# A change to a kernel

A Trainium2 kernel in raw Bass. Each change is traced through the code before it is run; then its result is given, and at the end why.

## The inputs

From the reference program:

~~~python
kernel_name = 'mk_conv_preact_d4_conv_nchw256_6ca2ab'
~~~

The reference program's inputs, by name, type and shape:

~~~text
x: float32 [8, 256, 64, 64]
L0_conv_w_cw: float32 [1, 2, 7, 7]
L0_conv_g_cw: float32 [1]
L0_conv_b_cw: float32 [1]
L0_conv_m_cw: float32 [1]
L0_conv_v_cw: float32 [1]
L0_conv_w_hc: float32 [1, 2, 7, 7]
L0_conv_g_hc: float32 [1]
L0_conv_b_hc: float32 [1]
L0_conv_m_hc: float32 [1]
L0_conv_v_hc: float32 [1]
L0_conv_w_hw: float32 [1, 2, 7, 7]
L0_conv_g_hw: float32 [1]
L0_conv_b_hw: float32 [1]
L0_conv_m_hw: float32 [1]
L0_conv_v_hw: float32 [1]
L0_conv_w1d: float32 [3, 1, 7]
L1_conv_weight: float32 [256, 256, 3, 3]
L1_conv_alphas: float32 [5]
L2_conv_W1: float32 [16, 256]
L2_conv_W2: float32 [256, 16]
L3_conv_w_qkv: float32 [256, 768]
L3_conv_b_qkv: float32 [768]
L3_conv_w_o: float32 [256, 256]
L3_conv_b_o: float32 [256]
L3_conv_rel_bias_table: float32 [225, 8]
~~~

## The kernel

This version passes the check below. Parts that the changes do not touch are left out, as marked.

~~~python
import numpy as np
import concourse.bass as bass
from concourse import mybir
from contextlib import ExitStack
NB, C, H, W = 8, 256, 64, 64
P = 128
CT = C // P
HW = H * W
CHUNK = 512
NCH = HW // CHUNK
ROWS = CHUNK // W
KS = 7
PAD = KS // 2
BAND = P + 2 * PAD
NM = 2 * KS
PT = W + 2 * PAD
PAIRS = HW // P
DJ = 5
C3 = 3
TAPS = C3 * C3
HP = H + 2
BLOCKS = (2, 4, 8, 16)
BMAX = BLOCKS[-1]
HEADS, WS, SHIFT = 8, 8, 4
DH = C // HEADS
TOK = WS * WS
NW = W // WS
GROUP = 8
HID = C // 16
EPS = 1e-5
FULL = 256.0
T_CW, T_HW, T_1D = 0, 2 * NM * BAND, 2 * NM * BAND + 2 * DJ * 2 * PT
W1D = 3 * P
T_ALL = T_1D + 3 * W1D
# ... lines 35 to 39 left out
def dwt_mean_weights(n):
    taps = np.asarray(DB8_LO, np.float32).astype(np.float64)
    flen = len(taps)
    source = np.pad(np.arange(n), flen - 1, mode="symmetric")[1:]
    count = (n + flen - 1) // 2
    u = np.zeros(n)
    for m in range(count):
        for k in range(flen):
            u[source[2 * m + k]] += taps[flen - 1 - k] / count
    return u
def build(nc, x, k_cw, k_hc, k_hw, bn, k_1d, w_conv, alphas, w1t, w2t, w_qkv, b_qkv, w_o, b_o,
          rel_t, c_gavg, c_ident, c_ind, c_ones3, c_mask, c_u, c_half, out):
    fp32, fp16 = mybir.dt.float32, mybir.dt.float16
    ALU, ACT, AX = mybir.AluOpType, mybir.ActivationFunctionType, mybir.AxisListType
    ABSMAX = bass.bass_isa.ReduceOp.absmax
    u_sum = float(dwt_mean_weights(W).sum())
    V, S, T, G = nc.vector, nc.scalar, nc.tensor, nc.gpsimd
    ctx = ExitStack()
    with ctx:
        def sb(name, shape, dt=fp32):
            return ctx.enter_context(nc.sbuf_tensor(name, shape, dt))
        def ps(name, shape):
            return ctx.enter_context(nc.psum_tensor(name, shape, fp32))
        def sem(name):
            s = ctx.enter_context(nc.semaphore(name))
            sems.append(s)
            return s
        sems = []
        X = sb("X", [P, CT, HW])
        g_raw = sb("g_raw", [P, CT * 2 * HP * HP], fp16)
        Gn = g_raw[:, 0:CT * HW * 2].bitcast(fp32).rearrange("p (t n) -> p t n", t=CT)
        halves = g_raw[:, :].rearrange("p (l t r c) -> p l t r c", l=2, t=CT, r=HP)
        cw_hi = sb("cw_hi", [P, CT, TAPS, C], fp16)
        cw_lo = sb("cw_lo", [P, CT, TAPS, C], fp16)
        qkv_hi = sb("qkv_hi", [P, CT, 3 * C], fp16)
        qkv_lo = sb("qkv_lo", [P, CT, 3 * C], fp16)
        wo = sb("wo", [P, CT, C])
        ind = sb("ind", [P, HW], fp16)
        toep = sb("toep", [P, 2, NM, BAND])
        t_hw = sb("t_hw", [P, 2 * DJ, 2, W])
        t_1d = sb("t_1d", [P, 3, W1D])
        bias = sb("bias", [P, 4, 2, CT, TOK])
        ident = sb("ident", [P, P])
        gavg = sb("gavg", [P, P])
        ones3 = sb("ones3", [3, P], fp16)
        ones256 = sb("ones256", [P, 1])
        zrow = sb("zrow", [1, 2 * P + 2 * PAD])
        uw = sb("uw", [P, W])
        half = sb("half", [P, 2])
        neg_half = sb("neg_half", [P, CT])
        bnp = sb("bnp", [P, 4, 3])
        bn_s = sb("bn_s", [P, 3])
        bn_b = sb("bn_b", [P, 3])
        w1 = sb("w1", [P, CT, HID])
        w2 = sb("w2", [HID, C])
        bq = sb("bq", [P, 6])
        bo = sb("bo", [P, CT])
        bvo = sb("bvo", [P, CT])
        q_scale = sb("q_scale", [P, 2])
        q_bias = sb("q_bias", [P, CT, 2])
        gm = sb("gm", [P, 8])
        conv_inv, qkv_inv = gm[:, 6:7], gm[:, 7:8]
        raw = sb("raw", [P, CT, 4, W])
        Z = sb("Z", [P, CT, 2, 2, PT])
        Z3 = sb("Z3", [P, 2, PAIRS + DJ - 1])
        ytj = sb("ytj", [P, 2 * C])
        yt = ytj[0:W, :].rearrange("p (m c) -> p m c", m=2)
        junk = (raw[:, :, :, :].rearrange("p a b c -> p (a b c)"), ytj[:, :])
        s12 = sb("s12", [P, CT, 2, W])
        s3 = sb("s3", [P, PAIRS])
        s3t = sb("s3t", [PAIRS, 3, P], fp16)
        ab = sb("ab", [P, CT, P])
        ab_hi = sb("ab_hi", [P, C], fp16)
# ... lines 113 to 130 left out
        alpha, beta, a3, b3, beta_o = (wch[:, i, :] for i in range(1, 6))
        tmp = sb("tmp", [P, 4, CHUNK])
        srow = tmp[0:3, :, :].rearrange("p a b -> p (a b)").bitcast(fp16)
        tok = sb("tok", [P, CT, CHUNK])
        tok_hi = sb("tok_hi", [P, CT, CHUNK], fp16)
# ... lines 136 to 148 left out
        F = ps("F", [P, 2, CHUNK])
        QP = ps("QP", [P, CHUNK])
        SP = ps("SP", [P, 2, CHUNK])
        PTR = ps("PTR", [P, CHUNK])
        O = ps("O", [P, 2, CHUNK])
        scratch_t = nc.dram_tensor("scratch_t", (P, T_ALL), fp32)
        scratch_x = nc.dram_tensor("scratch_x", (NB, C, HW), fp32)
        scratch_w = nc.dram_tensor("scratch_w", (C, C * TAPS), fp32)
# ... lines 157 to 176 left out
        act_seq = sem("act_seq")
        pool_seq = sem("pool_seq")
        gn_stats = sem("gn_stats")
        gn_mean = sem("gn_mean")
        gn_sq = sem("gn_sq")
        gn_var = sem("gn_var")
        gn_ve = sem("gn_ve")
        gn_rstd = sem("gn_rstd")
        gn_coef = sem("gn_coef")
        g_ready = sem("g_ready")
        f_tr = sem("f_tr")
        f_max = sem("f_max")
        z_ready = sem("z_ready")
        y_done = sem("y_done")
        y_copied = sem("y_copied")
        y_tr = sem("y_tr")
        e12_ready = sem("e12_ready")
        s12_ready = sem("s12_ready")
        csum_done = sem("csum_done")
        z3_ready = sem("z3_ready")
        y3_done = sem("y3_done")
        e3_ready = sem("e3_ready")
        s3_ready = sem("s3_ready")
        s3_tr = sem("s3_tr")
        s3_split = sem("s3_split")
        srow_in = sem("srow_in")
        s3b_done = sem("s3b_done")
        s3b_used = sem("s3b_used")
        pooled_set = sem("pooled_set")
        logits_done = sem("logits_done")
        lg_ready = sem("lg_ready")
        lg_exp = sem("lg_exp")
        ab_set = sem("ab_set")
        ab_tr = sem("ab_tr")
        ab_hi_set = sem("ab_hi_set")
        ab_lo_set = sem("ab_lo_set")
        gate_done = sem("gate_done")
        gated = sem("gated")
# ... lines 215 to 252 left out
            def __init__(self, eng, s):
                self.eng, self.s, self.n = eng, s, 0
            def link(self, ins):
                self.n += 1
                ins.then_inc(self.s, 1)
                self.eng.wait_ge(self.s, self.n)
        def dram(t, offset, dims):
            return bass.AP(t.tensor if isinstance(t, bass.AP) else t, offset, dims)
        def clear_semaphores():
            with nc.Block() as block:
                @block.gpsimd
                def _(pool):
                    for s in sems:
                        pool.sem_clear(s)
        WB = X[:, :, :].rearrange("p t n -> p (t n)")[:, 0:BMAX * 2 * BMAX * TAPS]
        WR = X[:, :, :].rearrange("p t n -> p (t n)")[:, 0:CT * C * TAPS].rearrange("p (t n) -> p t n", t=CT)
        acc = Gn.rearrange("p t n -> p (t n)")[:, 0:BMAX * 2 * BMAX * TAPS]
        tc = toep[:, :, :, :].rearrange("p a b c -> p (a b c)")[:, 0:BMAX * BMAX * TAPS]
        qkv_f = Gn.rearrange("p t n -> p (t n)")[:, 0:CT * 3 * C].rearrange("p (t n) -> p t n", t=CT)
        tcr = sb("tcr", [P, BMAX * BMAX * TAPS]) if False else Gn.rearrange("p t n -> p (t n)")[:, 4608:4608 + 2304]
        zeros = Gn.rearrange("p t n -> p (t n)")[:, 0:T_ALL]
        bias_rev = tok[:, :, :].rearrange("p t n -> p (t n)")[:, 0:2 * CT * TOK].rearrange(
            "p (s t m) -> p s t m", s=2, t=CT)
        mask = tmp[:, 0, 0:4 * TOK].rearrange("p (y m) -> p y m", y=4)
        with nc.Block() as block:
            small = [(gavg[:, :], c_gavg), (ident[:, :], c_ident), (ind[:, :], c_ind), (ones3[:, :], c_ones3),
# ... lines 279 to 288 left out
            def _(sp):
                for q in range(C // BMAX):
                    sp.dma_start(WB[8 * q:8 * q + 8, :].rearrange("p (r n) -> p r n", r=BMAX),
                                 dram(w_conv, q * BMAX * C * TAPS,
                                      [[2 * BMAX * TAPS, 8], [C * TAPS, BMAX], [1, 2 * BMAX * TAPS]])
                                 ).then_inc(wconv_in, 16)
                for dst, src in small:
                    sp.dma_start(dst, src).then_inc(consts_in, 16)
                sp.wait_ge(zero_set, 1)
                sp.dma_start(scratch_t[:, :], zeros).then_inc(zero_out, 16)
                sp.wait_ge(zero_out, 16)
                n = 0
                for m, k in enumerate((k_cw, k_hc)):
                    sp.dma_start(dram(scratch_t, T_CW + m * NM * BAND, [[T_ALL + 1, P], [BAND, NM], [1, KS]]),
                                 dram(k, 0, [[0, P], [KS, NM], [1, KS]])).then_inc(bands_out, 16)
                    n += 1
                for a in range(2):
                    for b in range(2):
                        for dj in range(DJ):
                            kh = 2 * (dj - 2) + a - b + PAD
                            if 0 <= kh < KS:
                                sp.dma_start(dram(scratch_t, a * W * T_ALL + T_HW + dj * 2 * PT + b * PT,
                                                  [[T_ALL + 1, W], [DJ * 2 * PT, 2], [1, KS]]),
                                             dram(k_hw, kh * KS, [[0, W], [KS * KS, 2], [1, KS]])
                                             ).then_inc(bands_out, 16)
                                n += 1
                sp.dma_start(dram(scratch_t, T_1D + P - PAD, [[T_ALL + 1, P], [W1D, 3], [1, KS]]),
                             dram(k_1d, 0, [[0, P], [KS, 3], [1, KS]])).then_inc(bands_out, 16)
                n += 1
                sp.wait_ge(bands_out, 16 * n)
                sp.wait_ge(wcirc_set, 1)
                sp.dma_start(toep[:, :, :, :].rearrange("p a b c -> p (a b c)"),
                             scratch_t[:, T_CW:T_HW]).then_inc(bands_in, 16)
                sp.dma_start(t_hw[:, :, :, :],
                             scratch_t[:, T_HW:T_1D].rearrange("p (m a w) -> p m a w", a=2, w=PT)[:, :, :, PAD:PAD + W]
                             ).then_inc(bands_in, 16)
                sp.dma_start(t_1d[:, :, :], scratch_t[:, T_1D:T_ALL].rearrange("p (k n) -> p k n", k=3)
                             ).then_inc(bands_in, 16)
                for q in range(C // BMAX):
                    sp.dma_start(dram(scratch_w, q * BMAX * C * TAPS,
                                      [[2 * BMAX * TAPS, 8], [C * TAPS, BMAX], [1, 2 * BMAX * TAPS]]),
                                 acc[8 * q:8 * q + 8, :].rearrange("p (r n) -> p r n", r=BMAX)
                                 ).then_inc(wcirc_out, 16)
                sp.wait_ge(wcirc_out, 16 * (C // BMAX))
                sp.dma_start(WR, scratch_w[:, :].rearrange("(t p) n -> p t n", p=P)).then_inc(wrow_in, 16)
                sp.dma_start(qkv_f, w_qkv.rearrange("(t p) n -> p t n", p=P)).then_inc(wrow_in, 16)
                sp.wait_ge(bands_in, 48)
            @block.gpsimd
            def _(pool):
                seq = Chain(pool, pool_seq)
                pool.memset(zeros, 0.0).then_inc(zero_set, 1)
                pool.memset(ones256[:, :], 1.0 / C)
                pool.memset(zrow[:, :], 0.0)
                pool.memset(neg_half[:, :], -0.5)
                pool.memset(Z[:, :, :, :, :], 0.0)
                pool.memset(Z3[:, :, :], 0.0)
                n = 0
                for h in range(HEADS):
                    cg, hs, h2 = h // 4, h // 2 % 2, h % 2
                    for yq in range(WS):
                        pool.dma_start(bias_rev[64 * h2 + 8 * yq:64 * h2 + 8 * yq + 8, hs, cg, :]
                                       .rearrange("p (y x) -> p y x", y=WS),
                                       dram(rel_t, h * (2 * WS - 1) ** 2 + yq * (2 * WS - 1),
                                            [[1, WS], [2 * WS - 1, WS], [1, WS]])).then_inc(bias_rev_in, 16)
                pool.wait_ge(consts_in, 16 * len(small))
                seq.link(pool.tensor_scalar(bn_s[:, :], bnp[:, 3, :], EPS, None, ALU.add))
                seq.link(pool.memset(gm[:, 0:3], -0.5))
                seq.link(pool.tensor_tensor(bn_s[:, :], bn_s[:, :], gm[:, 0:3], ALU.pow))
                seq.link(pool.tensor_tensor(bn_s[:, :], bn_s[:, :], bnp[:, 0, :], ALU.mult))
                seq.link(pool.tensor_tensor(bn_b[:, :], bn_s[:, :], bnp[:, 2, :], ALU.mult))
                seq.link(pool.tensor_tensor(bn_b[:, :], bnp[:, 1, :], bn_b[:, :], ALU.subtract))
                pool.tensor_scalar(bn_b[:, :], bn_b[:, :], 0.5, None, ALU.mult)
                pool.tensor_scalar(bn_s[:, :], bn_s[:, :], 0.5, None, ALU.mult).then_inc(setup_bn, 1)
                for i in range(2):
                    pool.wait_ge(setup_max, i + 1)
                    pool.partition_all_reduce(gm[:, 2 + i:3 + i], gm[:, i:i + 1], P, ABSMAX).then_inc(setup_gmax, 1)
            @block.scalar
            def _(act):
                act.wait_ge(setup_exp, 1)
                S.activation(al[:, 0, :], al[:, 1, :], ACT.Exp).then_inc(act_seq, 1)
                for n in range(18):
                    act.wait_ge(setup_tr, n + 1)
                    ti, tap = n // 9, n % 9
                    if True:
                        S.activation(cw_hi[:, ti, tap, :], F[:, n % 2, 0:C], ACT.Copy).then_inc(setup_hi, 1)
            @block.vector
            def _(dve):
# ... lines 376 to 386 left out
                for n, b in enumerate(BLOCKS):
                    size = BMAX * 2 * BMAX // b * TAPS
                    rb, pc = BMAX // b, 2 * BMAX // b
                    def blocks(ap, j, lo, count):
                        v = ap.rearrange("p (R r q c) -> p R r q c", R=rb, r=b, q=pc)
                        return v[:, :, j, :, lo * TAPS:(lo + count) * TAPS]
                    def diag(ap, lo, count):
                        v = ap[:, 0:size].rearrange("p (R q c) -> p R q c", R=rb, q=pc)
                        return v[:, :, :, lo * TAPS:(lo + count) * TAPS]
                    seq.link(V.tensor_copy(diag(tc, 0, b), blocks(WB, 0, 0, b)))
                    for j in range(1, b):
# ... lines 398 to 439 left out
            def _(pe):
                pe.wait_ge(setup_scaled, 1)
                pe.wait_ge(consts_in, 16 * len(small))
                rows = WR.rearrange("p t (i k) -> p t i k", k=TAPS)
                for n in range(18):
                    ti, tap = n // 9, n % 9
                    if n >= 2:
                        pe.wait_ge(setup_lo, n - 1)
                    for to in range(CT):
                        last = T.transpose(F[:, n % 2, P * to:P * to + P], rows[:, to, P * ti:P * ti + P, tap],
                                           ident[:, :])
                    last.then_inc(setup_tr, 1)
                for co in range(CT):
                    for ci in range(CT):
                        last = T.matmul(QP[:, co:co + 1], wo[:, ci, P * co:P * co + P], bq[:, 4 + ci:5 + ci],
                                        start=(ci == 0), stop=(ci == CT - 1))
                last.then_inc(setup_tr, 1)
        FRONT = ([f"stats{i}" for i in range(4)] + ["norm0a", "norm0b", "norm0c"] + [f"reduce{i}" for i in range(8)]
                 + ["csum0", "csum1", "hwconv", "hwgate", "hwrows"] + [f"band{i}" for i in range(4)]
                 + ["bandcopy", "bandturn"] + [f"hwmean{k}" for k in range(NCH)]
                 + ["logits", "mix", "mixturn"] + [f"gate{n}" for n in range(CT * NCH + 2)]
                 + ["norm1a", "norm1b", "norm1c"] + [f"split{n}" for n in range(4)]
                 + [f"conv{n}.{i}" for n in range(CT * NCH) for i in range(6)]
                 + ["norm2a", "norm2b", "norm2c", "squeeze", "excite", "norm3a", "norm3b", "norm3c", "coefs"])
        ATT = ([f"p{i}" for i in range(8)]
               + [f"{c}{r}" for r in range(NW) for c in "CDEFGHIJKALBM"])
        FILLS = ["q0.0", "q1.0", "k0.0", "k1.0", "v0.0", "v1.0"]
        for r in range(NW):
            if r + 1 < NW:
                FILLS += [f"{c}.{r + 1}" for c in ("q0", "q1", "k0", "k1")]
            for n, c in enumerate(("v0", "p0", "v1", "p1")):
                if c[0] == "p":
                    FILLS.append(f"{c}.{r}")
                elif r + 1 < NW:
                    FILLS.append(f"{c}.{r + 1}")
        FILL = {name: n for n, name in enumerate(FILLS)}
        def weight(step):
            if step.startswith("conv"):
                return W_CONV
            if step[:4] in ("norm", "sque", "exci", "coef"):
                return W_NORM
            if step.startswith("reduce"):
                return W_RED
            return W_L0
        def merged(has_front, has_att):
            if not has_front:
                return [("att", a) for a in ATT]
            if not has_att:
                return [("front", f) for f in FRONT]
            total = sum(weight(f) for f in FRONT)
            order, done, k = [], 0.0, 0
            for f in FRONT:
                order.append(("front", f))
                done += weight(f)
                while k < len(ATT) and k < done / total * len(ATT):
                    order.append(("att", ATT[k]))
                    k += 1
            return order
        def play(order, front, att):
            for kind, name in order:
                said = next(front if kind == "front" else att)
                assert said == name, (said, name)
        def row_pieces(r):
            return [(0, WS, WS * r + SHIFT)] if r < NW - 1 else [(0, SHIFT, WS * r + SHIFT), (SHIFT, SHIFT, 0)]
        def turn(image_f, image_a, prefetch):
          has_front, has_att = image_f is not None, image_a is not None
          order = merged(has_front, has_att)
          with nc.Block() as block:
            Zv = Z[:, :, :, :, :]
            def chunk(n):
                k, t = divmod(n, CT)
                return k, t, slice(CHUNK * k, CHUNK * k + CHUNK)
            def rows_view(ap):
                return ap.rearrange("p (r c) -> p r c", c=W)
            def keyed(ap):
                return ap.rearrange("p (n m) -> p n m", m=TOK)
            @block.sync
            def _(sp):
                def front():
                    for f in FRONT:
                        if f == "hwrows":
                            sp.wait_ge(s3_split, 1)
                            for k in range(3):
                                sp.dma_start(srow[k:k + 1, :].rearrange("k (j p) -> k j p", p=P), s3t[:, k, :]
                                             ).then_inc(srow_in, 16)
                        if f.startswith("conv") and f.endswith(".5"):
                            n = int(f[4:-2]) - 2
                            if n >= 0:
                                store_x2(n)
                        if f == "norm2a":
                            store_x2(CT * NCH - 2)
                            store_x2(CT * NCH - 1)
                        if f == "norm2b" and prefetch is not None:
                            fetch(CT * NCH - 2)
                            fetch(CT * NCH - 1)
                        if f == "coefs":
                            for i in range(4):
                                sp.wait_ge(x2_stored[i], 16 * CT * NCH // 4)
                            if prefetch is not None:
                                sp.wait_ge(x_next, 16 * CT * NCH)
                        yield f
                def store_x2(n):
                    k, t, px = chunk(n)
                    sp.wait_ge(x2_set, n + 1)
                    sp.dma_start(scratch_x[bass.ds(image_f, 1), P * t:P * t + P, px].rearrange("b p n -> p (b n)"),
                                 X[:, t, px]).then_inc(x2_stored[n % 4], 16)
                    if prefetch is not None and n >= 2 and n < CT * NCH - 1:
                        fetch(n - 2)
                    if prefetch is not None and n == CT * NCH - 1:
                        fetch(n - 2)
                def fetch(n):
                    k, t, px = chunk(n)
                    sp.wait_ge(x2_stored[n % 4], 16 * (n // 4 + 1))
                    sp.wait_ge(dwt_used, n + 1)
                    sp.dma_start(X[:, t, px], x[bass.ds(prefetch, 1), P * t:P * t + P, px].rearrange("b p n -> p (b n)")
                                 ).then_inc(x_next, 16)
                def load_rows(r):
                    if r >= 2:
                        sp.wait_ge(stored[r % 2], 16 * (r // 2))
                    for i0, n, row in row_pieces(r):
                        sp.dma_start(xr[:, r % 2, :, W * i0:W * (i0 + n)],
                                     scratch_x[bass.ds(image_a, 1), :, W * row:W * (row + n)]
                                     .rearrange("b (t p) n -> p (b t) n", p=P)).then_inc(xr_in[r % 2], 16)
# ... lines 563 to 583 left out
            @block.gpsimd
            def _(pool):
                def front():
                    def rstd(n):
                        pool.wait_ge(gn_ve, n + 1)
                        G.tensor_tensor(g_r, g_ve, neg_half[:, :], ALU.pow).then_inc(gn_rstd, 1)
                    for f in FRONT:
                        if f in ("norm0b", "norm1b", "norm2b", "norm3b"):
                            rstd(int(f[4]))
                        if f.startswith("gate"):
                            n = int(f[4:]) - 1
                            if 0 <= n < CT * NCH:
                                k, t, px = chunk(n)
                                pool.wait_ge(gated, n + 1)
                                G.tensor_tensor(X[:, t, px], X[:, t, px], Gn[:, t, px], ALU.add).then_inc(x1_set, 1)
                            if n == CT * NCH:
                                pool.wait_ge(x1_set, CT * NCH)
                                for l in range(2):
                                    for t in range(CT):
                                        G.memset(halves[:, l, t, 0::HP - 1, :], 0.0)
                                        last = G.memset(halves[:, l, t, 1:HP - 1, 0::HP - 1], 0.0)
                                last.then_inc(pads_set, 1)
                        if f.startswith("conv") and f.endswith(".1"):
                            weigh_rows(int(f[4:-2]) - 1)
                        if f == "norm2a":
                            weigh_rows(CT * NCH - 1)
                        yield f
                def weigh_rows(n):
                    if n < 0:
                        return
                    k, t, px = chunk(n)
                    pool.wait_ge(x2_set, n + 1)
                    if n >= 2:
                        pool.wait_ge(dwt_used, n - 1)
                    G.tensor_tensor(rows_view(tmp[:, 2 + n % 2, :]), rows_view(X[:, t, px]),
                                    uw[:, :].unsqueeze(1).to_broadcast([P, ROWS, W]), ALU.mult).then_inc(dwt_mul, 1)
                def center(u):
                    pool.wait_ge(s_max, u + 1)
                    G.tensor_tensor(keyed(sc[:, u % 4, :]), keyed(sc[:, u % 4, :]),
                                    mx[:, u % 4, :].unsqueeze(2).to_broadcast([P, 8, TOK]),
                                    ALU.subtract).then_inc(s_sub, 1)
                def normalise(u):
                    pool.wait_ge(p_rec, u + 1)
                    G.tensor_tensor(keyed(sc[:, u % 4, :]), keyed(sc[:, u % 4, :]),
                                    rec[:, u % 4, :].unsqueeze(2).to_broadcast([P, 8, TOK]),
                                    ALU.mult).then_inc(p_norm, 1)
                def att():
                    for i in range(8):
                        yield f"p{i}"
                    for r in range(NW):
                        u = 4 * r
                        for c in "CDEFGHIJKALBM":
                            if c in "DEFG":
                                center(u + "DEFG".index(c))
                            if c in "EFGH":
                                normalise(u + "EFGH".index(c))
                            yield f"{c}{r}"
                play(order, front(), att())
            @block.scalar
            def _(act):
                def front():
                    for f in FRONT:
                        if f.startswith("reduce") and int(f[6:]) < 4:
                            q = int(f[6:])
                            act.wait_ge(gn_coef, 1)
                            for t in range(CT):
                                piece = slice(HW // 4 * q, HW // 4 * (q + 1))
                                S.activation(Gn[:, t, piece], X[:, t, piece], ACT.Identity, bias=g_b[:, t:t + 1],
                                             scale=g_r[:, t:t + 1]).then_inc(g_ready, 1)
                        if f == "hwgate":
                            act.wait_ge(y3_done, 1)
                            S.activation(s3[:, :], F[:, 1, 0:PAIRS], ACT.Tanh, bias=bn_b[:, 2:3],
                                         scale=bn_s[:, 2:3]).then_inc(e3_ready, 1)
                        if f == "bandcopy":
                            act.wait_ge(y_done, 2)
                            for m in range(2):
                                S.activation(yt[:, m, :], F[0:W, m, PAD:PAD + C], ACT.Copy).then_inc(y_copied, 1)
                        if f == "bandturn":
                            act.wait_ge(y_tr, 1)
                            for m in range(2):
                                S.activation(s12[:, :, m, :],
                                             F[:, 0, 0:4 * W].rearrange("p (t m w) -> p t m w", t=CT, m=2)[:, :, m, :],
                                             ACT.Tanh, bias=bn_b[:, m:m + 1], scale=bn_s[:, m:m + 1]
                                             ).then_inc(e12_ready, 1)
                        if f == "mix":
                            act.wait_ge(lg_ready, 1)
                            S.activation(wt[:, :, :], wt[:, :, :], ACT.Exp).then_inc(lg_exp, 1)
                        if f == "mixturn":
                            act.wait_ge(ab_tr, 1)
                            S.activation(ab_hi[:, :], F[:, 0, 0:C], ACT.Copy).then_inc(ab_hi_set, 1)
                            S.activation(w3t[:, :], F[0:3, 1, 0:C], ACT.Copy).then_inc(ab_hi_set, 1)
                        if f.startswith("split"):
                            split(int(f[5:]))
                        if f.startswith("conv") and f.endswith(".0") and int(f[4:-2]) + 4 < CT * NCH:
                            split(int(f[4:-2]) + 4)
                        if f == "excite":
                            act.wait_ge(se_z, 1)
                            S.activation(wch[:, 0, :], F[:, 1, 0:CT], ACT.Tanh, scale=0.5).then_inc(se_exp, 1)
                        yield f
                def split(n):
                    k, t, px = chunk(n)
                    if n == 0:
                        act.wait_ge(gn_coef, 2)
                        act.wait_ge(pads_set, 1)
                    if n >= 2:
                        act.wait_ge(lo_set, n - 1)
                    S.activation(tmp[:, n % 2, :], X[:, t, px], ACT.Identity, bias=g_b[:, t:t + 1],
                                 scale=g_r[:, t:t + 1]).then_inc(nrm_set, 1)
                    S.activation(halves[:, 0, t, 1 + ROWS * k:1 + ROWS * k + ROWS, 1:1 + W], rows_view(X[:, t, px]),
                                 ACT.Identity, bias=g_b[:, t:t + 1], scale=g_r[:, t:t + 1]).then_inc(hi_set, 1)
                def tokens(r, t):
                    if r:
                        act.wait_ge(tok_lo_set, CT * r)
                        act.wait_ge(qp_done, FILL[f"v1.{r - 1}"] + 1)
                    if t == 0:
                        act.wait_ge(xr_in[r % 2], 16 * (r // 2 + 1) + 16 * (r == NW - 1))
                    src = rows_view(xr[:, r % 2, t, :])
                    dst = rows_view(tok[:, t, :])
                    high = tok_hi[:, t, :].rearrange("p (w i j) -> p w i j", w=NW, i=WS)
                    kw = dict(bias=c_b3[:, t:t + 1], scale=c_a3[:, t:t + 1])
                    S.activation(dst[:, :, 0:W - SHIFT], src[:, :, SHIFT:W], ACT.Identity, **kw)
                    S.activation(dst[:, :, W - SHIFT:W], src[:, :, 0:SHIFT], ACT.Identity, **kw).then_inc(tok_set, 1)
                    act.wait_ge(tok_set, CT * r + t + 1)
                    S.activation(high, tok[:, t, :].rearrange("p (i w j) -> p w i j", w=NW, i=WS),
                                 ACT.Copy).then_inc(tok_hi_set, 1)
                def residual(r, t):
                    S.activation(xr[:, r % 2, t, :], xr[:, r % 2, t, :], ACT.Identity, bias=c_beta[:, t:t + 1],
                                 scale=c_alpha[:, t:t + 1]).then_inc(x3_set, 1)
                def evacuate(name):
                    kind, r = name.split(".")
                    r, i = int(r), int(kind[1])
                    act.wait_ge(qp_done, FILL[name] + 1)
                    if kind[0] == "q":
                        if r:
                            act.wait_ge(s_done, 4 * r)
                        by_win = QP[:, :].rearrange("p (w n) -> p w n", n=TOK)
                        for h2 in range(2):
                            last = S.activation(qbd[:, i, :, h2, :], by_win, ACT.Identity, bias=q_bias[:, i, h2:h2 + 1],
                                                scale=q_scale[:, h2:h2 + 1])
                    elif kind[0] == "k":
                        last = S.activation(kk[:, i, :], QP[:, :], ACT.Identity, bias=bq[:, 2 + i:3 + i], scale=qkv_inv)
                    else:
                        if r:
                            act.wait_ge(pv_done, 4 * r)
                        last = S.activation(vv[:, 2 * i:2 * i + 2, :].rearrange("p a c -> p (a c)"), QP[:, :],
                                            ACT.Copy, scale=qkv_inv)
                    last.then_inc(qp_read, 1)
                def exponential(u):
                    act.wait_ge(s_sub, u + 1)
                    S.activation(sc[:, u % 4, :], sc[:, u % 4, :], ACT.Exp).then_inc(p_exp, 1)
                def turned(u):
                    act.wait_ge(pt_done, u + 1)
                    if u >= 2:
                        act.wait_ge(pv_done, u - 1)
                    S.activation(prt[:, u % 2, :], PTR[:, :], ACT.Copy).then_inc(pt_read, 1)
                def att():
                    first = [lambda: tokens(0, 0), lambda: tokens(0, 1)] + [
# ... lines 741 to 747 left out
                    for r in range(NW):
                        u, more = 4 * r, r + 1 < NW
                        for c in "CDEFGHIJKALBM":
# ... lines 751 to 760 left out
                            if c == "K":
                                act.wait_ge(pv_done, u + 4)
                                if r:
                                    act.wait_ge(qp_done, FILL[f"p1.{r - 1}"] + 1)
                                for par in range(2):
                                    last = S.activation(
                                        ot[:, :, :].rearrange("p g (c w n) -> p g c w n", w=2, n=TOK)[:, :, :, par, :],
                                        O[:, par, :].rearrange("p (g c n) -> p g c n", g=CT, n=TOK), ACT.Copy)
                                last.then_inc(o_read, 1)
                            if c in "AB" and more:
# ... lines 771 to 774 left out
            def _(dve):
                seq = Chain(dve, dve_seq)
                def norm_a(n):
                    dve.wait_ge(gn_mean, n + 1)
                    seq.link(V.tensor_copy(g_mean, F[:, 0, 0:CT]))
                    seq.link(V.tensor_tensor(g_dev, mv[:, :, 0], g_mean, ALU.subtract))
                    seq.link(V.tensor_tensor(g_sq, g_dev, g_dev, ALU.mult))
                    V.tensor_tensor(g_sq, g_sq, mv[:, :, 1], ALU.add).then_inc(gn_sq, 1)
                def norm_b(n):
                    dve.wait_ge(gn_var, n + 1)
                    V.tensor_scalar(g_ve, F[:, 1, 0:CT], EPS, None, ALU.add).then_inc(gn_ve, 1)
                def norm_c(n):
                    dve.wait_ge(gn_rstd, n + 1)
                    V.scalar_tensor_tensor(g_b, g_mean, -1.0, g_r, ALU.mult, ALU.mult).then_inc(gn_coef, 1)
                def chunk_stats(n):
                    k, t, px = chunk(n)
                    return V.bn_stats(stats[:, t, k, :], X[:, t, px])
                def moments():
                    for t in range(CT):
                        last = V.bn_aggr(mv[:, t, :], stats[:, t, :, :].rearrange("p k s -> p (k s)"))
                    return last
                def reduce(i):
                    t, kind = divmod(i, 4)
                    view = X[:, t, :].rearrange("p (h w) -> p w h" if kind < 2 else "p (h w) -> p h w", w=W)
                    return V.tensor_reduce(raw[:, t, kind, :], view, AX.X, ALU.add if kind % 2 else ALU.max)
                def front():
                    for i in range(4):
# ... lines 802 to 813 left out
                    for i in range(8):
                        last = reduce(i)
                        if i == 7:
                            seq.link(last)
                        for jj in (2 * i, 2 * i + 1):
                            dve.wait_ge(f_tr, jj + 1)
                            V.tensor_reduce(Z3[:, 0, 2 + 2 * jj:4 + 2 * jj],
                                            F[:, jj % 2, :].rearrange("p (j c) -> p j c", j=2), AX.X,
                                            ALU.max).then_inc(f_max, 1)
                        yield f"reduce{i}"
                    dve.wait_ge(gn_coef, 1)
                    seq.link(V.tensor_scalar(r64[:, :], g_r, 1.0 / W, None, ALU.mult))
                    for t in range(CT):
                        V.tensor_scalar(Zv[:, t, :, 0, PAD:PAD + W], raw[:, t, 0::2, :], g_r[:, t:t + 1],
                                        g_b[:, t:t + 1], ALU.mult, ALU.add)
                        last = V.tensor_scalar(Zv[:, t, :, 1, PAD:PAD + W], raw[:, t, 1::2, :], r64[:, t:t + 1],
                                               g_b[:, t:t + 1], ALU.mult, ALU.add)
                    last.then_inc(z_ready, 1)
                    yield "csum0"
                    yield "csum1"
                    dve.wait_ge(csum_done, 1)
                    V.tensor_copy(Z3[:, 1, 2:2 + PAIRS], F[:, 0, 0:PAIRS]).then_inc(z3_ready, 1)
                    yield "hwconv"
                    dve.wait_ge(e3_ready, 1)
                    V.tensor_scalar(s3[:, :], s3[:, :], 0.5, 0.5, ALU.mult, ALU.add).then_inc(s3_ready, 1)
                    yield "hwgate"
                    dve.wait_ge(s3_tr, 1)
                    seq.link(V.tensor_copy(s3t[:, 0, :], F[0:PAIRS, 0, 0:P]))
                    V.tensor_copy(s3t[:, 2, :], s3t[:, 0, :])
                    V.tensor_tensor(s3t[:, 1, :], F[0:PAIRS, 0, 0:P], s3t[:, 0, :], ALU.subtract).then_inc(s3_split, 1)
                    yield "hwrows"
                    for i in range(4):
                        yield f"band{i}"
                    yield "bandcopy"
                    dve.wait_ge(e12_ready, 2)
                    V.tensor_scalar(s12[:, :, :, :], s12[:, :, :, :], 0.5, 0.5, ALU.mult, ALU.add).then_inc(s12_ready, 1)
                    yield "bandturn"
                    for k in range(NCH):
                        dve.wait_ge(s3b_done, k + 1)
                        if k:
# ... lines 854 to 856 left out
                        for t in range(CT):
                            last = V.tensor_tensor_reduce(out=junk[t], in0=F[:, k % 2, :], in1=Gn[:, t, chunk(2 * k)[2]],
                                                          scale=1.0, scalar=0.0, op0=ALU.mult, op1=ALU.add,
                                                          accum_out=part[:, t, k:k + 1])
                        last.then_inc(s3b_used, 1)
                        yield f"hwmean{k}"
                    dve.wait_ge(s3b_used, NCH)
                    dve.wait_ge(s12_ready, 1)
                    for t in range(CT):
                        V.tensor_tensor_reduce(out=junk[t][:, 0:2 * W].rearrange("p (m w) -> p m w", m=2),
                                               in0=s12[:, t, :, :], in1=Zv[:, t, :, 1, PAD:PAD + W], scale=1.0,
                                               scalar=0.0, op0=ALU.mult, op1=ALU.add, accum_out=sm[:, 0, t:t + 1])
                    seq.link(V.reduce_sum(sm[:, 1, :], part[:, :, :], AX.X))
                    seq.link(V.tensor_scalar(sm[:, 1, :], sm[:, 1, :], 1.0 / (3 * HW), None, ALU.mult))
# ... lines 871 to 894 left out
                    for n in range(CT * NCH + 2):
                        if n < CT * NCH:
                            k, t, px = chunk(n)
                            dve.wait_ge(gate_done, n + 1)
                            V.tensor_tensor(Gn[:, t, px], Gn[:, t, px], F[:, n % 2, :], ALU.mult).then_inc(gated, 1)
                        if n >= 2:
                            dve.wait_ge(x1_set, n - 1)
# ... lines 902 to 928 left out
                    for t in range(CT):
                        V.tensor_tensor_reduce(out=junk[t][:, 0:H], in0=y1[:, t, :], in1=uw[:, :], scale=1.0,
                                               scalar=0.0, op0=ALU.mult, op1=ALU.add, accum_out=ysum[:, 0, t:t + 1])
                    norm_a(2)
# ... lines 933 to 971 left out
                def low_half(n):
                    k, t, px = chunk(n)
                    dve.wait_ge(nrm_set, n + 1)
                    dve.wait_ge(hi_set, n + 1)
                    rows = slice(1 + ROWS * k, 1 + ROWS * k + ROWS)
                    V.tensor_tensor(halves[:, 1, t, rows, 1:1 + W], rows_view(tmp[:, n % 2, :]),
                                    halves[:, 0, t, rows, 1:1 + W], ALU.subtract).then_inc(lo_set, 1)
                def add_conv(n):
                    k, t, px = chunk(n)
                    dve.wait_ge(conv_done, n + 1)
                    V.scalar_tensor_tensor(X[:, t, px], F[:, n % 2, :], conv_inv, X[:, t, px], ALU.mult,
                                           ALU.add).then_inc(x2_set, 1)
                def row_sums(n):
                    k, t, px = chunk(n)
                    dve.wait_ge(x2_set, n + 1)
                    chunk_stats(n)
                    dve.wait_ge(dwt_mul, n + 1)
                    V.tensor_reduce(y1[:, t, ROWS * k:ROWS * k + ROWS], rows_view(tmp[:, 2 + n % 2, :]), AX.X,
                                    ALU.add).then_inc(dwt_used, 1)
                def low_tokens(r, t):
                    dve.wait_ge(tok_hi_set, CT * r + t + 1)
                    if r:
                        dve.wait_ge(qp_done, FILL[f"v1.{r - 1}"] + 1)
                    V.tensor_tensor(tok_lo[:, t, :].rearrange("p (w i j) -> p w i j", w=NW, i=WS),
                                    tok[:, t, :].rearrange("p (i w j) -> p w i j", w=NW, i=WS),
                                    tok_hi[:, t, :].rearrange("p (w i j) -> p w i j", w=NW, i=WS),
                                    ALU.subtract).then_inc(tok_lo_set, 1)
                def scores(u):
# ... lines 1000 to 1004 left out
                    def add_bias(w0, w1_, kind):
                        span = slice(w0, w1_)
                        return V.tensor_tensor(
                            sc[:, buf, :].rearrange("p (g w m) -> p g w m", g=CT, w=4)[:, :, span, :],
                            SP[:, hs, :].rearrange("p (g w m) -> p g w m", g=CT, w=4)[:, :, span, :],
                            bias[:, kind, hs, :, :].unsqueeze(2).to_broadcast([P, CT, w1_ - w0, TOK]), ALU.add)
# ... lines 1011 to 1017 left out
                def total(u):
                    dve.wait_ge(p_exp, u + 1)
                    seq.link(V.tensor_reduce(sums[:, u % 4, :], keyed(sc[:, u % 4, :]), AX.X, ALU.add))
                    V.reciprocal(rec[:, u % 4, :], sums[:, u % 4, :]).then_inc(p_rec, 1)
                def add_attention(r, co):
# ... lines 1023 to 1026 left out
                    def piece(w0, w1_, j0, j1, col):
                        dst = img[:, :, col:col + (w1_ - w0) * (j1 - j0)].rearrange("p i (w j) -> p w i j", j=j1 - j0)
                        return V.tensor_tensor(dst, dst, win[:, w0:w1_, :, j0:j1], ALU.add)
                    piece(0, NW - 1, 0, WS, SHIFT)
                    piece(NW - 1, NW, 0, SHIFT, W - SHIFT)
# ... lines 1032 to 1054 left out
            def _(pe):
                def norm_mean(n):
                    pe.wait_ge(gn_stats, n + 1)
                    T.matmul(F[:, 0, 0:CT], gavg[:, :], mv[:, :, 0], start=True, stop=True).then_inc(gn_mean, 1)
                def norm_var(n):
                    pe.wait_ge(gn_sq, n + 1)
                    T.matmul(F[:, 1, 0:CT], gavg[:, :], g_sq, start=True, stop=True).then_inc(gn_var, 1)
                def band(i):
                    m, t = divmod(i, 2)
                    if t == 0:
                        T.matmul(F[0:W, m, 0:C + 2 * PAD], zrow[:, 0:W], zrow[:, :], start=True, stop=False,
                                 skip_group_check=True)
                    for j in range(NM):
                        last = T.matmul(F[0:W, m, P * t:P * t + BAND], Zv[:, t, m, j // KS, j % KS:j % KS + W],
                                        toep[:, m, j, :], start=False, stop=(t == CT - 1 and j == NM - 1),
                                        skip_group_check=True)
                    if t == CT - 1:
                        last.then_inc(y_done, 1)
                def front():
                    for i in range(4):
                        yield f"stats{i}"
                    norm_mean(0)
                    yield "norm0a"
                    norm_var(0)
                    yield "norm0b"
                    yield "norm0c"
                    for i in range(8):
                        for jj in (2 * i, 2 * i + 1):
                            if jj % (PAIRS // 8) == 0:
                                pe.wait_ge(g_ready, CT * (jj // (PAIRS // 8) + 1))
                            if jj >= 2:
                                pe.wait_ge(f_max, jj - 1)
                            else:
                                pe.wait_ge(gn_ve, 1)
                            for j in (2 * jj, 2 * jj + 1):
                                for t in range(CT):
                                    last = T.transpose(F[:, jj % 2, C * (j % 2) + P * t:C * (j % 2) + P * t + P],
                                                       Gn[:, t, P * j:P * j + P], ident[:, :])
                            last.then_inc(f_tr, 1)
                        yield f"reduce{i}"
                    pe.wait_ge(f_max, PAIRS // 2)
                    for i in range(2):
                        for j in range(PAIRS // 2 * i, PAIRS // 2 * (i + 1)):
                            for t in range(CT):
                                last = T.matmul(F[:, 0, j:j + 1], Gn[:, t, P * j:P * j + P], ones256[:, :],
                                                start=(t == 0), stop=(t == CT - 1))
                        if i:
                            last.then_inc(csum_done, 1)
                        yield f"csum{i}"
                    pe.wait_ge(z3_ready, 1)
                    for i in range(2 * DJ):
                        ch, dj = divmod(i, DJ)
                        last = T.matmul(F[:, 1, 0:PAIRS], t_hw[:, i, :, :].rearrange("p a w -> p (a w)"),
                                        Z3[:, ch, dj:dj + PAIRS], start=(i == 0), stop=(i == 2 * DJ - 1))
                    last.then_inc(y3_done, 1)
                    yield "hwconv"
                    yield "hwgate"
                    pe.wait_ge(s3_ready, 1)
                    T.transpose(F[0:PAIRS, 0, 0:P], s3[:, :], ident[:, :]).then_inc(s3_tr, 1)
                    yield "hwrows"
                    pe.wait_ge(z_ready, 1)
                    pe.wait_ge(s3_split, 1)
                    for i in range(4):
                        band(i)
                        yield f"band{i}"
                    pe.wait_ge(y_copied, 2)
                    yield "bandcopy"
                    for t in range(CT):
# ... lines 1123 to 1211 left out
                HALVES = ((qkv_hi, tok_hi), (qkv_hi, tok_lo), (qkv_lo, tok_hi))
# ... lines 1213 to 1252 left out
                def turn_probs(u):
                    pe.wait_ge(p_norm, u + 1)
                    if u:
                        pe.wait_ge(pt_read, u)
                    for b in range(4):
                        last = T.transpose(PTR[:, P * b:P * b + P], sc[:, u % 4, P * b:P * b + P], ident[:, :])
                    last.then_inc(pt_done, 1)
# ... lines 1260 to 1304 left out
            def _(sp):
                for t in range(CT):
                    sp.dma_start(X[:, t, :], x[0, P * t:P * t + P, :]).then_inc(x_loaded, 16)
                sp.wait_ge(x_loaded, 16 * CT)
# ... lines 1309 to 1317 left out
def shift_mask():
    img = np.zeros((H, W), np.int32)
    cnt = 0
    for hs in (slice(0, -WS), slice(-WS, -SHIFT), slice(-SHIFT, None)):
        for ws_ in (slice(0, -WS), slice(-WS, -SHIFT), slice(-SHIFT, None)):
            img[hs, ws_] = cnt
            cnt += 1
    mw = img.reshape(NW, WS, NW, WS).transpose(0, 2, 1, 3).reshape(NW, NW, TOK)
    kinds = np.stack([mw[0, 0], mw[0, -1], mw[-1, 0], mw[-1, -1]])
    mask = np.where(kinds[:, :, None] != kinds[:, None, :], -100.0, 0.0).astype(np.float32)
    return np.concatenate([mask.transpose(1, 0, 2)] * 2, axis=0)
def constants():
    gavg = np.kron(np.eye(P // GROUP), np.ones((GROUP, GROUP)) / GROUP).astype(np.float32)
    ind = np.zeros((P, H, W), np.float16)
    ind[np.arange(W), :, np.arange(W)] = 1
    ind[W + np.arange(H), np.arange(H), :] = 1
    ones3 = np.zeros((3, P), np.float16)
    ones3[0:2] = 1
    half = np.zeros((P, 2), np.float32)
    half[np.arange(P), np.arange(P) // DH % 2] = 1
    return {"c_gavg": gavg, "c_ident": np.eye(P, dtype=np.float32), "c_ind": ind.reshape(P, HW),
            "c_ones3": ones3, "c_mask": shift_mask(), "c_u": dwt_mean_weights(W).astype(np.float32), "c_half": half}
def kernel(**inputs):
# ... lines 1341 to 1365 left out
    for name, v in arrays.items():
        v = np.ascontiguousarray(v)
        feed[f"in_{name}"] = v
        args.append(nc.dram_tensor(f"in_{name}", v.shape, mybir.dt.from_np(v.dtype), kind="ExternalInput").ap())
    out = nc.dram_tensor("out_x", (NB, C, HW), mybir.dt.float32, kind="ExternalOutput").ap()
# ... lines 1371 to 1374 left out
~~~

## The check

Each version is built for the chip and then run in the instruction-level simulator with its race detector on. The run must end, and the outputs must be finite and agree with the reference within bounds. A version can fail by a data race, a semaphore race, a deadlock, NaN or inf, wrong values, a read of memory that it has not written, or a refusal by the build. The simulator fills memory that was never written with NaN and refuses most reads of bytes that still belong to an earlier tile.

## Change 1, to the kernel above

~~~diff
--- before.py
+++ after.py
@@ -82,7 +82,6 @@
         ident = sb("ident", [P, P])
         gavg = sb("gavg", [P, P])
         ones3 = sb("ones3", [3, P], fp16)
-        ones256 = sb("ones256", [P, 1])
         zrow = sb("zrow", [1, 2 * P + 2 * PAD])
         uw = sb("uw", [P, W])
         half = sb("half", [P, 2])
@@ -192,8 +191,7 @@
         y_tr = sem("y_tr")
         e12_ready = sem("e12_ready")
         s12_ready = sem("s12_ready")
-        csum_done = sem("csum_done")
-        z3_ready = sem("z3_ready")
+        f_sum = sem("f_sum")
         y3_done = sem("y3_done")
         e3_ready = sem("e3_ready")
         s3_ready = sem("s3_ready")
@@ -337,7 +335,6 @@
             def _(pool):
                 seq = Chain(pool, pool_seq)
                 pool.memset(zeros, 0.0).then_inc(zero_set, 1)
-                pool.memset(ones256[:, :], 1.0 / C)
                 pool.memset(zrow[:, :], 0.0)
                 pool.memset(neg_half[:, :], -0.5)
                 pool.memset(Z[:, :, :, :, :], 0.0)
@@ -455,7 +452,7 @@
                                         start=(ci == 0), stop=(ci == CT - 1))
                 last.then_inc(setup_tr, 1)
         FRONT = ([f"stats{i}" for i in range(4)] + ["norm0a", "norm0b", "norm0c"] + [f"reduce{i}" for i in range(8)]
-                 + ["csum0", "csum1", "hwconv", "hwgate", "hwrows"] + [f"band{i}" for i in range(4)]
+                 + ["zpool", "hwconv", "hwgate", "hwrows"] + [f"band{i}" for i in range(4)]
                  + ["bandcopy", "bandturn"] + [f"hwmean{k}" for k in range(NCH)]
                  + ["logits", "mix", "mixturn"] + [f"gate{n}" for n in range(CT * NCH + 2)]
                  + ["norm1a", "norm1b", "norm1c"] + [f"split{n}" for n in range(4)]
@@ -643,6 +640,10 @@
             def _(act):
                 def front():
                     for f in FRONT:
+                        if f.startswith("reduce"):
+                            channel_means(int(f[6:]) - 1)
+                        if f == "zpool":
+                            channel_means(7)
                         if f.startswith("reduce") and int(f[6:]) < 4:
                             q = int(f[6:])
                             act.wait_ge(gn_coef, 1)
@@ -680,6 +681,17 @@
                             act.wait_ge(se_z, 1)
                             S.activation(wch[:, 0, :], F[:, 1, 0:CT], ACT.Tanh, scale=0.5).then_inc(se_exp, 1)
                         yield f
+                def channel_means(i):
+                    if i < 0:
+                        return
+                    for jj in (2 * i, 2 * i + 1):
+                        act.wait_ge(f_tr, jj + 1)
+                        if jj >= 2:
+                            act.wait_ge(f_sum, jj - 1)
+                        for j in range(2):
+                            last = S.activation(tmp[:, jj % 2, C * j:C * j + C], F[:, jj % 2, C * j:C * j + C], ACT.Copy,
+                                                scale=1.0 / C, accum_out=Z3[:, 1, 2 + 2 * jj + j:3 + 2 * jj + j])
+                        last.then_inc(f_sum, 1)
                 def split(n):
                     k, t, px = chunk(n)
                     if n == 0:
@@ -829,10 +841,7 @@
                         last = V.tensor_scalar(Zv[:, t, :, 1, PAD:PAD + W], raw[:, t, 1::2, :], r64[:, t:t + 1],
                                                g_b[:, t:t + 1], ALU.mult, ALU.add)
                     last.then_inc(z_ready, 1)
-                    yield "csum0"
-                    yield "csum1"
-                    dve.wait_ge(csum_done, 1)
-                    V.tensor_copy(Z3[:, 1, 2:2 + PAIRS], F[:, 0, 0:PAIRS]).then_inc(z3_ready, 1)
+                    yield "zpool"
                     yield "hwconv"
                     dve.wait_ge(e3_ready, 1)
                     V.tensor_scalar(s3[:, :], s3[:, :], 0.5, 0.5, ALU.mult, ALU.add).then_inc(s3_ready, 1)
@@ -1084,6 +1093,7 @@
                                 pe.wait_ge(g_ready, CT * (jj // (PAIRS // 8) + 1))
                             if jj >= 2:
                                 pe.wait_ge(f_max, jj - 1)
+                                pe.wait_ge(f_sum, jj - 1)
                             else:
                                 pe.wait_ge(gn_ve, 1)
                             for j in (2 * jj, 2 * jj + 1):
@@ -1092,16 +1102,9 @@
                                                        Gn[:, t, P * j:P * j + P], ident[:, :])
                             last.then_inc(f_tr, 1)
                         yield f"reduce{i}"
+                    yield "zpool"
                     pe.wait_ge(f_max, PAIRS // 2)
-                    for i in range(2):
-                        for j in range(PAIRS // 2 * i, PAIRS // 2 * (i + 1)):
-                            for t in range(CT):
-                                last = T.matmul(F[:, 0, j:j + 1], Gn[:, t, P * j:P * j + P], ones256[:, :],
-                                                start=(t == 0), stop=(t == CT - 1))
-                        if i:
-                            last.then_inc(csum_done, 1)
-                        yield f"csum{i}"
-                    pe.wait_ge(z3_ready, 1)
+                    pe.wait_ge(f_sum, PAIRS // 2)
                     for i in range(2 * DJ):
                         ch, dj = divmod(i, DJ)
                         last = T.matmul(F[:, 1, 0:PAIRS], t_hw[:, i, :, :].rearrange("p a w -> p (a w)"),
~~~

### Trace

**Step 1. The hunks in order.**
1. Removes the SBUF tensor `ones256`, [P, 1].
2. Replaces semaphores `csum_done` and `z3_ready` with `f_sum`.
3. Drops the GpSimd memset of `ones256`.
4. `FRONT`: `csum0`, `csum1` become one step, `zpool`.
5. ACT `front`: `channel_means(i-1)` at every `reduce{i}`, and `channel_means(7)` at `zpool`.
6. New `channel_means`: reads both F banks, writes `tmp[:, 0:2, :]` and `Z3[:, 1, 2..33]`, increments `f_sum`.
7. DVE: the two csum yields, the `csum_done` wait and the copy into `Z3[:, 1]` go; it yields `zpool`.
8. PE: a `f_sum` wait is added before transposes with jj >= 2.
9. PE: the ones256 matmuls and the `z3_ready` wait go; `f_sum` >= 16 precedes the hw convolution.

**Step 2. Removed names.** The printed users of `ones256` are its memset and the deleted matmul. The printed users of `csum_done` and `z3_ready` are all deleted too. PE lines 1123 to 1211 are left out, and nothing is guessed about them.

**Step 3. Do the step lists agree?** SP, GpSimd and ACT iterate `FRONT`. DVE yields `reduce7`, `zpool`, `hwconv`. PE yields `reduce7`, then `zpool`, and its waits after that yield belong to `hwconv`. `play` asserts the same names, so the orders match. `weight` treats `zpool` as an ordinary `W_L0` step.

**Step 4. Can the new waits form a cycle?** PAIRS = 4096/128 = 32, so jj runs 0..15.
- First trip: ACT at `reduce0` skips the means and raises `g_ready` to 2. PE at jj = 0 and 1 needs `g_ready` 2 and `gn_ve` 1, and gives `f_tr` 1 and 2.
- ACT at `reduce1` takes jj = 0 and 1 with `f_tr` 1 and 2, giving `f_sum` 1 and 2, then makes `g_ready` 4. PE at jj = 2 and 3 needs `f_max` and `f_sum` 1 and 2.
- Middle: PE at jj = 8 needs `g_ready` 6, raised by ACT at `reduce2`, and `f_sum` 7, reached when ACT handles jj = 6 in `channel_means(3)` at `reduce4`. From other engines that call needs only `f_tr` 7 and 8, from PE's `reduce3`; its `f_sum` 5 and 6 come from ACT's own `channel_means(2)` at `reduce3`.
- Last: ACT at `zpool` handles jj = 14 and 15 with `f_tr` 15 and 16. PE's `f_sum` 16 is then met in `hwconv`.

Each wait points to an earlier point in the shared order, so no cycle appears in the printed front code. The unseen part of `att` is not judged.

**Step 5. Values and indices.** The transpose puts pair-row pixels on partitions and channels on columns: `C * (j % 2) + P * t`. ACT sums 256 columns per j with `scale=1.0 / C`, which is the channel mean for pixel block 2*jj + j. Destinations: jj = 0 gives columns 2 and 3, jj = 7 gives 16 and 17, jj = 15 gives 32 and 33. `Z3` has 36 columns, so all are in range, and the pads 0, 1, 34, 35 keep the setup memset. The old matmul produced the same column per j. The Trainium skill's activation tables page says the accumulator output adds fp32 results along the free dimension. It does not give the reset rule between instructions; nothing is rested on that.

**Step 6. Is the `tmp` junk write safe?** ACT writes `tmp[:, jj % 2, :]`. For jj = 2 it waits on `f_sum` 1, so jj = 0 has completed. The final jj wait on `f_sum` 14. `srow` aliases `tmp[0:3]`, and the DMA into it waits on `s3_split`, which follows `s3_tr`, `s3_ready`, `e3_ready`, `y3_done` and PE's `f_sum` 16. The order closes it. `split` later writes the same rows from ACT, after `gn_coef` 2.

**Step 7. Is `Z3` ordered for PE?** DVE writes row 0 and increments `f_max`; ACT writes row 1 and increments `f_sum`. PE executes `pe.wait_ge(f_max, PAIRS // 2)` and `pe.wait_ge(f_sum, PAIRS // 2)` before the first Z3 matmul. Only the second activation of each jj increments, and ACT's queue is strict FIFO with jj's two writes at disjoint columns. The writers touch disjoint rows.

**Step 8. Is PE ordered against both readers of F?** For jj = 2, bank 0 is overwritten after `f_max` 1 and `f_sum` 1, so both readers of jj = 0 have finished. For jj = 15, bank 1 needs 14 of each, covering jj = 13. The hw convolution writes bank 1 after 16 of each. PE against either reader closes.

**Step 9. Are the two readers ordered against each other?** F is [P, 2, 512] fp32, so each index in its middle dimension spans 2 KiB, one bank. DVE:
`dve.wait_ge(f_tr, jj + 1)` then `V.tensor_reduce(Z3[:, 0, ...], F[:, jj % 2, :] ...)`.
ACT:
`act.wait_ge(f_tr, jj + 1)` then `S.activation(tmp[:, jj % 2, ...], F[:, jj % 2, C * j:C * j + C] ...)`.

At jj = 0 both are released by `f_tr` = 1 and read bank 0 on all 128 partitions. At jj = 7 both wait for 8 and read bank 1; at jj = 15 both wait for 16 and read bank 1. ACT's other wait, `f_sum` >= jj - 1, concerns its own earlier work. DVE waits on no `f_sum`, and ACT waits on no `f_max`. PE's double wait holds back only the next write of the bank, so it orders neither reader of the same jj.

Does it matter that both only read? The Trainium skill's PSUM page says two different engines on one bank and quadrant at once raise `PSUM_COLLISION`, ScalarE-read with VectorE-read included, and that colliding reads mostly return wrong data. All four quadrants are shared here.

**Step 10. Does the schedule happen to keep them apart?** DVE runs `reduce(i)` over 4096 elements before each pair of max reductions, which can delay it for an even jj. For odd jj, DVE has just finished the even one and ACT may be waiting on the same `f_tr`. ACT can also be delayed by `g_ready` pieces or attention work. None of these delays is an order, so the overlap remains possible at every jj.

**Step 11. Other legality.** ACT reads PSUM and writes fp32 SBUF, which its engine allows. `Copy` with a scale already appears in `evacuate`. An activation with `accum_out` has no other printed use; the Trainium skill lists an accumulator output for ACTIVATE.

**Step 12. Weighing.** Step lists, counts, indices, `tmp` aliasing and PE's overwrites close. What stays open is step 9: DVE and ACT read one PSUM bank for the same jj with nothing between them, all sixteen times. It is the first and only fault found. The remaining doubt is whether the detector treats two reads as a bank conflict. The forecast is a failure as a PSUM bank conflict between `tensor_reduce` and the `channel_means` activations, met first in the early `reduce` steps.

Verdict before the run: it fails with a data race (chance of passing: 30 in 100).

### Result

The version failed with a data race.

~~~text
PsumBankConflict: PSUM bank conflict (core 0): Activation READ(F) and the earlier DVE READ(F) both use PSUM bank 0, partitions 0-31, and nothing orders them: the earlier instruction is DVE instruction #223 and engine Activation is only synchronized with DVE instructions through #221.
Prior Instruction I-1103 : DVE TensorReduce wait:S[f_tr]>=1 out=[dt.float32@Z3_set+2:[[72, 128], [1, 2]]] in=[dt.float32@F_set:[[1024, 128], [256, 2], [1, 256]]] op=AluOpType.max axis=AxisListType.X  update:S[f_max]++1
Current Instruction I-935 : ACT Activation wait:S[f_tr]>=1 out=[dt.float32@tmp_set:[[2048, 128], [1, 256]], dt.float32@Z3_set+38:[[72, 128], [1, 1]]] in=[dt.float32@F_set:[[1024, 128], [1, 256]], 0, 0.00390625, 0] func=ActivationFunctionType.Copy 
~~~

## Trying a fix

Step 9 found this fault. In the message, DVE #223 (`TensorReduce`) and the ACT `Activation` both wait for `S[f_tr]>=1` and read F bank 0 at jj = 0. ACT is ordered only through DVE #221, so it needs `f_max`.

~~~diff
--- before.py
+++ after.py
@@ -686,5 +686,5 @@
                         return
                     for jj in (2 * i, 2 * i + 1):
-                        act.wait_ge(f_tr, jj + 1)
+                        act.wait_ge(f_max, jj + 1)
                         if jj >= 2:
                             act.wait_ge(f_sum, jj - 1)
~~~

`f_max` at jj + 1 follows DVE's read of that bank and, through `f_tr`, PE's write. PE's `f_sum` wait keeps DVE's read two jj later behind ACT. No cycle arises: ACT handles pair i at the step after DVE's `reduce{i}`. Bank numbers and counts stay. The remaining risks are the reset of `accum_out` between activations and unprinted uses of `tmp`; both seem smaller than the chance of passing. Chance of passing: 84 in 100.

The patched version passed the check.

The pass confirms that `f_max` orders the two reads. It cures the fault by fixing the order at each jj, DVE first and ACT second; DVE may still read the next bank while ACT reads this one. PE's own `f_max` wait before the transposes is now implied by `f_sum`. No printed line shows another place to mend.

## Why change 1 failed

The PSUM rule given in step 9 decides the case: two engines on one bank and quadrant at the same time collide, a ScalarE read against a VectorE read included. By that rule a chip whose reads overlap would raise `PSUM_COLLISION` and mostly return wrong data.

Before the change, DVE was the only printed reader of F in the `reduce` steps, so PE's wait on `f_max` was enough. ACT's first printed read of F in `front` then came at `hwgate`, behind `y3_done`.

The trace in hindsight. Step 9 decided it and holds. The failing run also settles the doubt in step 12: the checker does count two reads as a bank conflict. Step 8 holds as well, and so does step 4's finding that the printed front code has no cycle; the repair builds on both. The closing sentence of step 4 is too strong, though: some waits point to the same step on another engine, as PE's `f_sum` 7 at jj = 8 in `reduce4` points to ACT's `reduce4`. No cycle follows, because ACT's means there need from other engines only what PE and DVE did by `reduce3`.

The reset rule for `accum_out`, left open in step 5, is not settled for a chip; the pass of the patched version, with that operand unchanged, shows only that the simulator's values were accepted. Steps 2 and 4 set aside the left-out PE and `att` lines; the finding rests on neither.

To carry over. When a change lets a second engine access a PSUM bank and quadrant that another engine also accesses, check that the two accesses are ordered, directly or through a chain of waits, even if both only read. Making the next writer wait for both readers does not order the two reads.
